# A change to a kernel

A Trainium2 kernel in raw Bass. Each change is traced through the code before it is run; then its result is given, and at the end why.

## The kernel

This version passes the check below.

~~~python
import concourse.bass as bass
from concourse import mybir
from contextlib import ExitStack
def metaformer_kernel(nc, x, ln0_g, ln0_b, ln1_g, ln1_b, ln2_g, ln2_b,
                      W_out, W_whiten, W_key, W_recep, W_value,
                      W_ffn, V_ffn, bn_gamma, bn_beta, out):
    f32, f32r, i32 = mybir.dt.float32, mybir.dt.float32r, mybir.dt.int32
    ALU, ACT, AX = mybir.AluOpType, mybir.ActivationFunctionType, mybir.AxisListType
    B, C, H, Wd = x.shape
    T = H * Wd
    N = 512
    NT = B * T // N
    TPB = T // N
    HB = W_key.shape[0] // C
    L = 32
    CPT = N // L
    NC = T // L
    BLK = N // C
    WARM = 14
    TOL = 2.0 ** -21
    G = 2
    GC = NC // G
    GT = TPB // G
    LN_EPS = 1e-5
    KAPPA = (1.0 + LN_EPS) ** -0.5
    EPS0 = LN_EPS * 1e-6 / (1.0 + LN_EPS)
    x_d = x.rearrange("b c h w -> b c (h w)")
    out_d = out.rearrange("b c h w -> b c (h w)")
    xp_d = nc.dram_tensor("x_prime", (C, NT * N), f32, kind="Internal").ap()
    wx_d = nc.dram_tensor("w_x", (C, NT * N), f32, kind="Internal").ap()
    ctx = ExitStack()
    with ctx:
        def sb(name, cols, dt=f32, rows=C):
            return ctx.enter_context(nc.sbuf_tensor(name, [rows, cols], dt))
        def sem(name):
            return ctx.enter_context(nc.semaphore(name))
        def sems(name, n):
            return [sem(f"{name}{i}") for i in range(n)]
        ident = sb("ident", C)
        center = sb("center", C)
        neg_half = sb("neg_half", BLK)
        vecs = sb("vecs", 8)
        g1, b1, g2, b2, gamma, beta = (vecs[:, k:k + 1] for k in range(2, 8))
        ln0_rows = sb("ln0_rows", 2 * N)
        g0_row, b0_row = ln0_rows[:, 0:N], ln0_rows[:, N:2 * N]
        hid_bias = sb("hid_bias", HB + 1)
        key_hi, key_lo = sb("key_hi", HB * C, f32r), sb("key_lo", HB * C, f32r)
        rec_hi, rec_lo = sb("rec_hi", C, f32r), sb("rec_lo", C, f32r)
        wf_T = sb("wf_T", C)
        value_T = sb("value_T", HB * C)
        small_T = sb("small_T", 4 * C)
        out_T, rec_T, ffn_T, V_T = (small_T[:, k * C:(k + 1) * C] for k in range(4))
        y2_hi, y2_lo = sb("y2_hi", N, f32r), sb("y2_lo", N, f32r)
        wx_even = sb("wx_even", T)
        arena = sb("arena", 44 * N)
        wx_buf = [wx_even[:, :], arena[:, 0:T]]
        arena_at = [0]
        def tile(n=1):
            at = arena_at[0]
            arena_at[0] += n
            return [arena[:, (at + k) * N:(at + k + 1) * N] for k in range(n)]
        x_in = tile(8)
        (xn,), (xg,), (u,) = (tile() for _ in range(3))
        t0, t1 = tile(2), tile(2)
        (sg,), (y1,), (gate,), (y2,) = (tile() for _ in range(4))
        xt = tile(4)
        relu = tile(HB)
        hid = tile(HB)
        recep = tile(2)
        (rkv,) = tile()
        xp = tile(2)
        (wn,) = tile()
        wx = tile(2)
        assert arena_at[0] <= 44
        stage = arena[:, T:T + 3 * 4 * N]
        LNS = ("0", "1", "2", "e")
        st = {k: sb(f"st{k}", BLK * 6) for k in LNS}
        mv = {k: sb(f"mv{k}", BLK * 2) for k in LNS}
        veps = {k: sb(f"veps{k}", BLK) for k in LNS}
        rs = {k: sb(f"rs{k}", BLK) for k in LNS}
        shift0 = sb("shift0", BLK)
        bn_parts = sb("bn_parts", NT * 6)
        bn_mv = sb("bn_mv", 2)
        bn_small = sb("bn_small", 3)
        bn_scale = sb("bn_scale", 1)
        bn_bias = sb("bn_bias", 1)
        warm_y = sb("warm_y", NC)
        start_y = sb("start_y", NC)
        pre = sb("pre", NC)
        diff = pre
        agree = sb("agree", B)
        agree_all = sb("agree_all", 1)
        agree_f = sb("agree_f", 1, rows=1)
        agree_i = sb("agree_i", 1, i32, rows=1)
        banks = [ctx.enter_context(nc.psum_tensor(f"bank{k}", [C, N], f32)) for k in range(8)]
        p_x, p_u, p_xp, p_wx, p_ha, p_hb, p_y2, p_kv = banks
        p_hid = (p_hb, p_ha, p_y2, p_hb)
        weights_in, pool_prep, dve_prep, pe_prep = (sem(n) for n in ("weights_in", "pool_prep", "dve_prep", "pe_prep"))
        x_loaded = sems("x_loaded", 8)
        xp_stored = sems("xp_stored", 2)
        wx_stored = sems("wx_stored", 2)
        var_ok = {k: sem(f"var{k}_ok") for k in LNS}
        mv_part = {k: sem(f"mv{k}_part") for k in LNS}
        aggr_turn = sem("aggr_turn")
        shift0_ok, u_ok, y2_ok, wn_ok, y2_lo_ok, rkv_ok, t1_ok, xt_ok, bn_ok = (
            sem(n) for n in ("shift0_ok", "u_ok", "y2_ok", "wn_ok", "y2_lo_ok", "rkv_ok", "t1_ok", "xt_ok", "bn_ok"))
        rs_ok = {k: sem(f"rs{k}_ok") for k in LNS}
        xg_ok, t0_ok, gate_ok, xp_ok = (sem(n) for n in ("xg_ok", "t0_ok", "gate_ok", "xp_ok"))
        hid_ok, sg_ok, y1_ok, xn_ok, y2_hi_ok, recep_ok, relu_ok, wx_ok = (
            sem(n) for n in ("hid_ok", "sg_ok", "y1_ok", "xn_ok", "y2_hi_ok", "recep_ok", "relu_ok", "wx_ok"))
        x_tr, t1_tr, xp_tr, u_tr, y2_tr, wn_tr = (
            sem(n) for n in ("x_tr", "t1_tr", "xp_tr", "u_tr", "y2_tr", "wn_tr"))
        att_mm, rec_mm, hid_mm, kva_mm, kv_mm, wx_mm = (
            sem(n) for n in ("att_mm", "rec_mm", "hid_mm", "kva_mm", "kv_mm", "wx_mm"))
        bn_dve, bn_pool, bn_ready = sem("bn_dve"), sem("bn_pool"), sem("bn_ready")
        wx_back = sems("wx_back", 2)
        stage_in = sems("stage_in", 3)
        stage_out = sems("stage_out", 3)
        z_mm, pre_ok, y_ok = sems("z_mm", G), sems("pre_ok", G), sems("y_ok", G)
        start_ok, added, checked, checked_part, flag_mm, flag_part, flag_ok = (
            sem(n) for n in ("start_ok", "added", "checked", "checked_part", "flag_mm", "flag_part", "flag_ok"))
        seq_in, seq_out, seq_free, seq_z, seq_pre, seq_y, seq_add, seq_zero = (
            sem(n) for n in ("seq_in", "seq_out", "seq_free", "seq_z", "seq_pre", "seq_y", "seq_add", "seq_zero"))
        PREP_DMAS = 8 + 2 * BLK + 7
        LAG = 7
        FIRST = LAG + 3
        LOOP_END = (NT - FIRST) // 8 * 8
        def phase1(eng, step):
            for i in range(FIRST):
                step(0, i)
            with eng.Fori(0, LOOP_END - 7, 8) as base:
                for m in range(FIRST, FIRST + 8):
                    step(base, m)
            for i in range(FIRST + LOOP_END, NT + LAG):
                step(0, i)
        def live(base, n):
            return not isinstance(base, int) or 0 <= base + n < NT
        def wait(eng, s, count):
            if not isinstance(count, int) or count > 0:
                eng.wait_ge(s, count)
        def ring(base, m, size, each=16):
            return base * (each // size) + each * (m // size + 1)
        seq_wx = wx_even[:, 0:B * N].rearrange("c (b n) -> c b n", b=B)
        seq_xp = wx_even[:, B * N:2 * B * N].rearrange("c (b n) -> c b n", b=B)
        seq_y_buf = start_y[:, 0:B]
        seq_pre_buf = pre[:, 0:B]
        def blocks(ap):
            return ap.rearrange("p (j c) -> p j c", c=C)
        def by_block(buf):
            return buf[:, :].rearrange("p (j k) -> p j k", j=BLK)
        def per_token(ap):
            return ap.unsqueeze(2).to_broadcast([C, BLK, C])
        def by_step(buf):
            return buf.rearrange("p (t s c) -> p t s c", s=L, c=CPT)
        def group_of(buf, g, s):
            return by_step(buf)[:, g * GT:(g + 1) * GT, bass.ds(s, 1), :].rearrange("p t s c -> p (t s) c")
        def cols(ap):
            return ap.rearrange("p (t c) -> p t c", c=CPT)
        block = ctx.enter_context(nc.Block())
        @block.sync
        def _(sp):
            for k, v in enumerate((ln0_g, ln0_b, ln1_g, ln1_b, ln2_g, ln2_b, bn_gamma, bn_beta)):
                sp.dma_start(vecs[:, k:k + 1], v.rearrange("(c o) -> c o", o=1)).then_inc(weights_in, 16)
            for k, v in enumerate((ln0_g, ln0_b)):
                for j in range(BLK):
                    at = k * N + j * C
                    sp.dma_start(ln0_rows[:, at:at + C], v.partition_broadcast(C)).then_inc(weights_in, 16)
            sp.dma_start(hid[0][:, :].rearrange("p (j c) -> p j c", c=C),
                         W_key.rearrange("(j p) c -> p j c", p=C)).then_inc(weights_in, 16)
            sp.dma_start(hid[1][:, :], W_value).then_inc(weights_in, 16)
            for k, w in enumerate((W_out, W_recep, W_ffn, V_ffn)):
                sp.dma_start(hid[2][:, k * C:(k + 1) * C], w).then_inc(weights_in, 16)
            sp.dma_start(hid[3][:, 0:C], W_whiten).then_inc(weights_in, 16)
            def load_and_store(b, base, m):
                if live(base, m - 8):
                    wait(sp, xt_ok, base + m - 7)
                if live(base, m):
                    col = (base + m - b * TPB) * N
                    sp.dma_start(x_in[m % 8], x_d[b, :, bass.ds(col, N)]).then_inc(x_loaded[m % 8], 16)
                if live(base, m - 10):
                    wait(sp, xp_ok, base + m - 9)
                    sp.dma_start(xp_d[:, bass.ds((base + m - 10) * N, N)], xp[m % 2]).then_inc(xp_stored[m % 2], 16)
                if live(base, m - 12):
                    wait(sp, wx_ok, base + m - 11)
                    sp.dma_start(wx_d[:, bass.ds((base + m - 12) * N, N)], wx[m % 2])\
                      .then_inc(wx_stored[m % 2], 16)
            for m in range(16):
                load_and_store(0, 0, m)
            for b in range(B):
                if b == 2:
                    for s in wx_stored:
                        sp.wait_ge(s, 16 * TPB // 2)
                    sp.dma_start(wx_buf[0], wx_d[:, 0:T]).then_inc(wx_back[0], 16)
                with sp.Fori(max(b * TPB, 16), (b + 1) * TPB - 7, 8) as base:
                    for m in range(8):
                        load_and_store(b, base, m)
            for m in range(NT, NT + 12):
                load_and_store(B - 1, 0, m)
            for s in xp_stored + wx_stored:
                sp.wait_ge(s, 16 * NT // 2)
            sp.wait_ge(bn_ok, NT)
            sp.dma_start(wx_buf[1], wx_d[:, T:2 * T]).then_inc(wx_back[1], 16)
            SW = 4 * N
            NS = NT // 4
            def stage_load(k):
                if k >= 3:
                    sp.wait_ge(stage_out[k % 3], 16 * (k // 3))
                sp.dma_start(stage[:, (k % 3) * SW:(k % 3 + 1) * SW], xp_d[:, k * SW:(k + 1) * SW])\
                  .then_inc(stage_in[k % 3], 16)
            stage_load(0)
            stage_load(1)
            for k in range(NS):
                if k + 2 < NS:
                    stage_load(k + 2)
                sp.wait_ge(added, 4 * (k + 1))
                b, col = k // (TPB // 4), k % (TPB // 4) * SW
                sp.dma_start(out_d[b, :, col:col + SW], stage[:, (k % 3) * SW:(k % 3 + 1) * SW])\
                  .then_inc(stage_out[k % 3], 16)
                if (k + 1) % (TPB // 4) == 0 and b + 2 < B:
                    sp.wait_ge(checked, b + 1)
                    sp.dma_start(wx_buf[b % 2], wx_d[:, (b + 2) * T:(b + 3) * T]).then_inc(wx_back[b % 2], 16)
            for s in range(3):
                sp.wait_ge(stage_out[s], 16 * ((NS - 1 - s) // 3 + 1))
            sp.wait_ge(flag_ok, 1)
            ok = sp.alloc_register("sp_ok")
            sp.reg_load(ok, agree_i[0:1, 0:1])
            with sp.If_eq(ok, 0):
                with sp.Fori(0, TPB) as t:
                    for dst, src in ((seq_wx, wx_d), (seq_xp, xp_d)):
                        sp.dma_start(dst, src.rearrange("c (b n) -> c b n", b=B)[:, :, bass.ds(t * N, N)])\
                          .then_inc(seq_in, 16)
                    sp.wait_ge(seq_add, (t + 1) * N)
                    sp.dma_start(out_d.rearrange("b c n -> c b n")[:, :, bass.ds(t * N, N)], seq_xp)\
                      .then_inc(seq_out, 16)
                    sp.wait_ge(seq_out, (t + 1) * 16)
                    sp.sem_inc(seq_free, 1)
            with sp.Else():
                sp.nop()
        @block.tensor
        def _(pe):
            pe.wait_ge(weights_in, 16 * PREP_DMAS)
            pe.wait_ge(pool_prep, 3)
            for j in range(HB):
                pe.transpose(p_x[:, j * C:(j + 1) * C], hid[0][:, j * C:(j + 1) * C], ident[:, :])
                pe.transpose(p_y2[:, j * C:(j + 1) * C], hid[1][:, j * C:(j + 1) * C], ident[:, :])
                mm = pe.transpose(p_xp[:, j * C:(j + 1) * C], hid[2][:, j * C:(j + 1) * C], ident[:, :])
            mm.then_inc(pe_prep, 1)
            pe.wait_ge(dve_prep, 5)
            pe.matmul(p_u[:, 0:C], center[:, :], ffn_T, start=True, stop=True)
            pe.matmul(p_ha[:, :], hid[3][:, 0:C], sg, start=True, stop=True)
            pe.matmul(p_hb[:, 0:C], hid[3][:, 0:C], rec_T, start=True, stop=True).then_inc(pe_prep, 1)
            pe.wait_ge(dve_prep, 10)
            for j in range(HB):
                pe.matmul(p_kv[:, j:j + 1], y1[:, j * C:(j + 1) * C], b2, start=True, stop=True)
            pe.matmul(p_kv[:, HB:HB + 1], gate[:, 0:C], b2, start=True, stop=True)
            pe.matmul(p_x[:, :], center[:, :], y2, start=True, stop=True)
            pe.matmul(p_y2[:, 0:C], center[:, :], u[:, 0:C], start=True, stop=True).then_inc(pe_prep, 1)
            pe.wait_ge(dve_prep, 15)
            def turn(bank, tile):
                for j in range(BLK):
                    mm = pe.transpose(bank[:, j * C:(j + 1) * C], tile[:, j * C:(j + 1) * C], ident[:, :])
                return mm
            def mm3(bank, hi, lo, m_hi, m_lo):
                pe.matmul(bank, lo, m_hi, start=True, stop=False)
                pe.matmul(bank, hi, m_lo, start=False, stop=False)
                return pe.matmul(bank, hi, m_hi, start=False, stop=True)
            def mm_tokens(bank, tile, weights):
                for j in range(BLK):
                    mm = pe.matmul(bank[:, j * C:(j + 1) * C], tile[:, j * C:(j + 1) * C], weights,
                                   start=True, stop=True)
                return mm
            def step(base, m):
                n0, n1, n2, n3, n4, n5, n6 = (m - k for k in range(7))
                def hidden(j):
                    mm3(p_hid[j][:, :], key_hi[:, j * C:(j + 1) * C], key_lo[:, j * C:(j + 1) * C],
                        y2_hi[:, :], y2_lo[:, :]).then_inc(hid_mm, 1)
                def value(second):
                    for j in range(2 * second, 2 * second + 2):
                        wait(pe, hid_ok, 4 * (base + n4) + j + 1)
                        mm = pe.matmul(p_kv[:, :], value_T[:, j * C:(j + 1) * C], hid[j],
                                       start=(j == 0), stop=(j == HB - 1))
                    mm.then_inc(kv_mm if second else kva_mm, 1)
                if live(base, n0):
                    wait(pe, x_loaded[n0 % 8], ring(base, n0, 8))
                    wait(pe, xn_ok, base + n0)
                    turn(p_x, x_in[n0 % 8]).then_inc(x_tr, 1)
                if live(base, n3):
                    wait(pe, y2_ok, base + n3 + 1)
                    wait(pe, relu_ok, 4 * (base + n3) - 1)
                    turn(p_y2, y2).then_inc(y2_tr, 1)
                if live(base, n2):
                    wait(pe, gate_ok, base + n2 + 1)
                    if not live(base, n1):
                        wait(pe, t1_ok, base + n2)
                    mm_tokens(p_u, gate, out_T).then_inc(att_mm, 1)
                if live(base, n4):
                    wait(pe, rkv_ok, base + n4)
                    value(0)
                if live(base, n5):
                    wait(pe, xp_ok, base + n5 + 1)
                    if live(base, n5 - 2):
                        wait(pe, wx_ok, base + n5 - 1)
                    else:
                        wait(pe, mv_part["e"], 2 * (base + n5) - 1)
                    turn(p_xp, xp[n5 % 2]).then_inc(xp_tr, 1)
                if live(base, n4):
                    value(1)
                if live(base, n3):
                    wait(pe, y2_hi_ok, base + n3 + 1)
                    wait(pe, y2_lo_ok, base + n3 + 1)
                    mm3(p_ha[:, :], rec_hi[:, :], rec_lo[:, :], y2_hi[:, :], y2_lo[:, :]).then_inc(rec_mm, 1)
                    wait(pe, relu_ok, 4 * (base + n3))
                    hidden(0)
                if live(base, n1):
                    wait(pe, u_ok, base + n1 + 1)
                    wait(pe, t1_ok, base + n1)
                    turn(p_u, u).then_inc(u_tr, 1)
                if live(base, n2):
                    wait(pe, t1_ok, base + n2 + 1)
                    if live(base, n6):
                        wait(pe, wn_ok, base + n6 + 1)
                    else:
                        wait(pe, xt_ok, base + n2)
                    turn(p_wx, t1[n2 % 2]).then_inc(t1_tr, 1)
                if live(base, n3):
                    wait(pe, recep_ok, base + n3 + 1)
                    hidden(1)
                    hidden(2)
                if live(base, n6):
                    wait(pe, wn_ok, base + n6 + 1)
                    if live(base, n5):
                        wait(pe, mv_part["e"], 2 * (base + n5) + 1)
                    else:
                        wait(pe, wx_ok, base + n6)
                    turn(p_xp, wn).then_inc(wn_tr, 1)
                if live(base, n3):
                    wait(pe, relu_ok, 4 * (base + n3) + 1)
                    hidden(3)
                if live(base, n5):
                    if live(base, n2):
                        wait(pe, xt_ok, base + n2 + 1)
                    mm_tokens(p_wx, xp[n5 % 2], wf_T[:, :]).then_inc(wx_mm, 1)
            phase1(pe, step)
            def v_y(g, y):
                pe.matmul(banks[g][:, 0:GC], V_T, y, start=True, stop=True).then_inc(z_mm[g], 1)
            pe.wait_ge(bn_ok, NT)
            for b in range(B):
                done = b * (WARM + L)
                with pe.Fori(1, WARM) as w:
                    for g in range(G):
                        pe.wait_ge(y_ok[g], w + done)
                        v_y(g, warm_y[:, g * GC:(g + 1) * GC])
                pe.wait_ge(start_ok, 2 * b + 2)
                for g in range(G):
                    v_y(g, start_y[:, g * GC:(g + 1) * GC])
                with pe.Fori(1, L) as s:
                    for g in range(G):
                        pe.wait_ge(y_ok[g], s + done + WARM)
                        v_y(g, group_of(wx_buf[b % 2], g, s - 1))
            pe.wait_ge(checked, B + 1)
            pe.transpose(banks[2][0:1, 0:C], agree_all[:, :], ident[:, :]).then_inc(flag_mm, 1)
            pe.wait_ge(flag_ok, 1)
            ok = pe.alloc_register("pe_ok")
            pe.reg_load(ok, agree_i[0:1, 0:1])
            with pe.If_eq(ok, 0):
                pe.wait_ge(seq_zero, 1)
                pe.matmul(banks[3][:, 0:B], V_T, seq_y_buf, start=True, stop=True).then_inc(seq_z, 1)
                with pe.Fori(1, T) as k:
                    pe.wait_ge(seq_y, k)
                    pe.matmul(banks[3][:, 0:B], V_T, seq_y_buf, start=True, stop=True).then_inc(seq_z, 1)
            with pe.Else():
                pe.nop()
        @block.vector
        def _(dve):
            dve.wait_ge(pool_prep, 3)
            dve.wait_ge(weights_in, 16 * PREP_DMAS)
            dve.tensor_scalar(center[:, :], ident[:, :], -1.0 / C, None, ALU.add).then_inc(dve_prep, 1)
            dve.tensor_scalar(g0_row, g0_row, KAPPA, None, ALU.mult).then_inc(dve_prep, 1)
            dve.wait_ge(pe_prep, 1)
            dve.tensor_copy(sg, p_x[:, :]).then_inc(dve_prep, 1)
            dve.tensor_scalar(value_T[:, :], p_y2[:, :], 2.0, None, ALU.mult).then_inc(dve_prep, 1)
            dve.tensor_copy(small_T[:, :], p_xp[:, :]).then_inc(dve_prep, 1)
            dve.wait_ge(pe_prep, 2)
            dve.tensor_copy(wf_T[:, :], p_u[:, 0:C]).then_inc(dve_prep, 1)
            dve.tensor_copy(y1, p_ha[:, :]).then_inc(dve_prep, 1)
            dve.tensor_copy(gate[:, 0:C], p_hb[:, 0:C]).then_inc(dve_prep, 1)
            dve.tensor_scalar(y2, p_ha[:, :], g2, None, ALU.mult).then_inc(dve_prep, 1)
            dve.tensor_scalar(u[:, 0:C], p_hb[:, 0:C], g2, None, ALU.mult).then_inc(dve_prep, 1)
            dve.wait_ge(pe_prep, 3)
            dve.tensor_copy(hid_bias[:, :], p_kv[:, 0:HB + 1]).then_inc(dve_prep, 1)
            dve.tensor_copy(key_hi[:, :], p_x[:, :]).then_inc(dve_prep, 1)
            dve.tensor_copy(rec_hi[:, :], p_y2[:, 0:C]).then_inc(dve_prep, 1)
            dve.wait_ge(dve_prep, 13)
            dve.tensor_tensor(key_lo[:, :], p_x[:, :], key_hi[:, :].bitcast(f32), ALU.subtract).then_inc(dve_prep, 1)
            dve.tensor_tensor(rec_lo[:, :], p_y2[:, 0:C], rec_hi[:, :].bitcast(f32), ALU.subtract).then_inc(dve_prep, 1)
            def sums(k, tile, base, n):
                wait(dve, mv_part[k], 2 * (base + n))
                for j in range(BLK):
                    s_ = dve.bn_stats(st[k][:, 6 * j:6 * j + 6], tile[:, j * C:(j + 1) * C])
                s_.then_inc(mv_part[k], 1)
            def mean_var(k, base, n):
                wait(dve, mv_part[k], 2 * (base + n) + 1)
                wait(dve, var_ok[k], base + n)
                dve.sem_inc(aggr_turn, 1)
                for j in range(BLK):
                    s_ = dve.bn_aggr(mv[k][:, 2 * j:2 * j + 2], st[k][:, 6 * j:6 * j + 6])
                s_.then_inc(mv_part[k], 1)
            def add_eps(k, eps, base, n):
                wait(dve, mv_part[k], 2 * (base + n) + 2)
                wait(dve, rs_ok[k], base + n)
                dve.tensor_scalar(veps[k][:, :], by_block(mv[k])[:, :, 1], eps, None, ALU.add).then_inc(var_ok[k], 1)
            def scale_tokens(dst, k, src):
                return dve.tensor_tensor(blocks(dst), blocks(src), per_token(rs[k][:, :]), ALU.mult)
            def step(base, m):
                n0, n1, n2, n3, n4, n5, n6, n7 = (m - k for k in range(8))
                if live(base, n0):
                    wait(dve, x_tr, base + n0 + 1)
                    sums("0", p_x, base, n0)
                    wait(dve, shift0_ok, base + n0)
                    mean_var("0", base, n0)
                    add_eps("0", EPS0, base, n0)
                if live(base, n2):
                    wait(dve, att_mm, base + n2 + 1)
                    wait(dve, t1_tr, base + n2 - 1)
                    wait(dve, y2_ok, base + n2 - 1)
                    dve.tensor_tensor(t1[n2 % 2], p_u[:, :], t0[n2 % 2], ALU.add).then_inc(t1_ok, 1)
                if live(base, n6):
                    wait(dve, rs_ok["e"], base + n6 + 1)
                    wait(dve, wx_mm, base + n6 + 1)
                    wait(dve, wn_tr, base + n6)
                    scale_tokens(wn, "e", p_wx[:, :]).then_inc(wn_ok, 1)
                if live(base, n0):
                    wait(dve, rs_ok["0"], base + n0 + 1)
                    wait(dve, xn_ok, base + n0)
                    dve.scalar_tensor_tensor(out=shift0[:, :], in0=by_block(mv["0"])[:, :, 0], scalar=-1.0,
                                             in1=rs["0"][:, :], op0=ALU.mult, op1=ALU.mult).then_inc(shift0_ok, 1)
                if live(base, n2):
                    wait(dve, t1_ok, base + n2 + 1)
                    sums("2", t1[n2 % 2], base, n2)
                if live(base, n3):
                    wait(dve, y2_hi_ok, base + n3 + 1)
                    wait(dve, hid_mm, 4 * (base + n3))
                    dve.tensor_tensor(y2_lo[:, :], p_y2[:, :], y2_hi[:, :].bitcast(f32), ALU.subtract)\
                       .then_inc(y2_lo_ok, 1)
                if live(base, n2):
                    mean_var("2", base, n2)
                if live(base, n1):
                    wait(dve, rs_ok["1"], base + n1 + 1)
                    wait(dve, u_tr, base + n1)
                    for j in range(BLK):
                        s_ = dve.tensor_scalar(u[:, j * C:(j + 1) * C], t0[n1 % 2][:, j * C:(j + 1) * C],
                                               mv["1"][:, 2 * j:2 * j + 1], rs["1"][:, j:j + 1],
                                               ALU.subtract, ALU.mult)
                    s_.then_inc(u_ok, 1)
                if live(base, n5):
                    wait(dve, xp_tr, base + n5 + 1)
                    sums("e", p_xp, base, n5)
                if live(base, n4):
                    wait(dve, kv_mm, base + n4 + 1)
                    wait(dve, recep_ok, base + n4 + 1)
                    wait(dve, xp_ok, base + n4)
                    dve.tensor_tensor(rkv, p_kv[:, :], recep[n4 % 2], ALU.mult).then_inc(rkv_ok, 1)
                if live(base, n2):
                    add_eps("2", LN_EPS, base, n2)
                if live(base, n5):
                    mean_var("e", base, n5)
                if live(base, n2):
                    wait(dve, t1_tr, base + n2 + 1)
                    wait(dve, xp_ok, base + n2 - 3)
                    dve.scalar_tensor_tensor(out=xt[n2 % 4], in0=p_wx[:, :], scalar=2.0, in1=x_in[n2 % 8],
                                             op0=ALU.mult, op1=ALU.add).then_inc(xt_ok, 1)
                if live(base, n0):
                    wait(dve, t0_ok, base + n0 + 1)
                    sums("1", t0[n0 % 2], base, n0)
                if live(base, n7):
                    wait(dve, wx_ok, base + n7 + 1)
                    dve.bn_stats(bn_parts[:, bass.ds((base + n7) * 6, 6)], wx[n7 % 2]).then_inc(bn_ok, 1)
                if live(base, n5):
                    add_eps("e", LN_EPS, base, n5)
                if live(base, n2):
                    wait(dve, rs_ok["2"], base + n2 + 1)
                    wait(dve, y2_tr, base + n2)
                    scale_tokens(y2, "2", t1[n2 % 2]).then_inc(y2_ok, 1)
                if live(base, n0):
                    wait(dve, u_ok, base + n0)
                    mean_var("1", base, n0)
                    add_eps("1", LN_EPS, base, n0)
            phase1(dve, step)
            dve.wait_ge(bn_ok, NT)
            dve.bn_aggr(bn_mv[:, :], bn_parts[:, :]).then_inc(bn_dve, 1)
            dve.wait_ge(bn_dve, 1)
            dve.tensor_scalar(bn_small[:, 0:1], bn_mv[:, 1:2], LN_EPS, None, ALU.add).then_inc(bn_dve, 1)
            dve.wait_ge(bn_pool, 1)
            dve.tensor_tensor(bn_scale[:, :], gamma, bn_small[:, 1:2], ALU.mult).then_inc(bn_dve, 1)
            dve.wait_ge(bn_dve, 3)
            dve.tensor_tensor(bn_small[:, 2:3], bn_mv[:, 0:1], bn_scale[:, :], ALU.mult).then_inc(bn_dve, 1)
            dve.wait_ge(bn_dve, 4)
            dve.tensor_tensor(bn_bias[:, :], beta, bn_small[:, 2:3], ALU.subtract).then_inc(bn_ready, 1)
            for b in range(B):
                buf = wx_buf[b % 2]
                done = b * (WARM - 1 + L)
                y_done = b * (WARM + L)
                def argument(g, s, count):
                    dve.wait_ge(z_mm[g], count)
                    dve.scalar_tensor_tensor(out=cols(pre[:, g * GC:(g + 1) * GC]), in0=group_of(buf, g, s),
                                             scalar=bn_scale[:, 0:1], in1=cols(banks[g][:, 0:GC]),
                                             op0=ALU.mult, op1=ALU.add).then_inc(pre_ok[g], 1)
                dve.wait_ge(bn_ready, 1)
                dve.wait_ge(wx_back[b % 2], 16 * (b // 2 + 1))
                with dve.Fori(1, WARM) as w:
                    for g in range(G):
                        argument(g, w + (L - WARM), w + done)
                for g in range(G):
                    dve.wait_ge(y_ok[g], y_done + WARM)
                dve.tensor_copy(start_y[:, 1:NC], warm_y[:, 0:NC - 1]).then_inc(start_ok, 1)
                dve.memset(start_y[:, 0:1], 0.0).then_inc(start_ok, 1)
                for g in range(G):
                    argument(g, 0, done + WARM)
                with dve.Fori(1, L) as s:
                    for g in range(G):
                        argument(g, s, s + done + WARM)
                for g in range(G):
                    dve.wait_ge(y_ok[g], y_done + WARM + L)
                dve.tensor_tensor(cols(diff[:, :]), by_step(buf)[:, :, L - 1, :], cols(warm_y[:, :]), ALU.subtract)\
                   .then_inc(checked_part, 1)
                dve.wait_ge(checked_part, 4 * b + 1)
                dve.tensor_tensor(diff[:, :], diff[:, :], diff[:, :], ALU.mult).then_inc(checked_part, 1)
                dve.wait_ge(checked_part, 4 * b + 2)
                dve.tensor_scalar(diff[:, :], diff[:, :], TOL * TOL, None, ALU.is_le).then_inc(checked_part, 1)
                dve.wait_ge(checked_part, 4 * b + 3)
                dve.tensor_reduce(agree[:, b:b + 1], diff[:, :], AX.X, ALU.min).then_inc(checked, 1)
                dve.wait_ge(checked, b + 1)
                dve.nop().then_inc(checked_part, 1)
            dve.tensor_reduce(agree_all[:, :], agree[:, :], AX.X, ALU.min).then_inc(checked, 1)
            dve.wait_ge(flag_mm, 1)
            dve.tensor_reduce(agree_f[:, :], banks[2][0:1, 0:C], AX.X, ALU.min).then_inc(flag_part, 1)
            dve.wait_ge(flag_part, 1)
            dve.tensor_copy(agree_i[:, :], agree_f[:, :]).then_inc(flag_ok, 1)
            dve.wait_ge(flag_ok, 1)
            ok = dve.alloc_register("dve_ok")
            dve.reg_load(ok, agree_i[0:1, 0:1])
            with dve.If_eq(ok, 0):
                dve.memset(seq_y_buf, 0.0).then_inc(seq_zero, 1)
                with dve.Fori(0, TPB) as t:
                    with dve.Fori(0, CPT) as c:
                        with dve.Fori(0, L) as s:
                            k = t * N + c * L + s
                            dve.wait_ge(seq_in, (t + 1) * 32)
                            dve.wait_ge(seq_z, k + 1)
                            dve.scalar_tensor_tensor(out=seq_pre_buf, in0=seq_wx[:, :, bass.ds(s * CPT + c, 1)]
                                                     .rearrange("p b o -> p (b o)"),
                                                     scalar=bn_scale[:, 0:1], in1=banks[3][:, 0:B],
                                                     op0=ALU.mult, op1=ALU.add).then_inc(seq_pre, 1)
                            dve.wait_ge(seq_y, k + 1)
                            at = seq_xp[:, :, bass.ds(c * L + s, 1)].rearrange("p b o -> p (b o)")
                            dve.tensor_tensor(at, at, seq_y_buf, ALU.add).then_inc(seq_add, 1)
            with dve.Else():
                dve.nop()
        @block.scalar
        def _(act):
            act.wait_ge(dve_prep, 15)
            def step(base, m):
                n0, n1, _, n3, _, _, n6 = (m - k for k in range(7))
                def relus(blocks_):
                    for j in blocks_:
                        wait(act, hid_mm, 4 * (base + n3) + j + 1)
                        wait(act, hid_ok, 4 * (base + n3) - 3 + j)
                        act.activation(relu[j], p_hid[j][:, :], ACT.Relu,
                                       bias=hid_bias[:, j:j + 1]).then_inc(relu_ok, 1)
                def squares(blocks_):
                    for j in blocks_:
                        wait(act, relu_ok, 4 * (base + n3) + j + 1)
                        wait(act, kva_mm if j < 2 else kv_mm, base + n3)
                        act.activation(hid[j], relu[j], ACT.Square).then_inc(hid_ok, 1)
                if live(base, n3):
                    wait(act, y2_tr, base + n3 + 1)
                    wait(act, hid_mm, 4 * (base + n3))
                    act.activation(y2_hi[:, :], p_y2[:, :], ACT.Copy).then_inc(y2_hi_ok, 1)
                if live(base, n0):
                    wait(act, shift0_ok, base + n0 + 1)
                    wait(act, xg_ok, base + n0)
                    for j in range(BLK):
                        s_ = act.activation(xn[:, j * C:(j + 1) * C], p_x[:, j * C:(j + 1) * C], ACT.Identity,
                                            bias=shift0[:, j:j + 1], scale=rs["0"][:, j:j + 1])
                    s_.then_inc(xn_ok, 1)
                if live(base, n3):
                    wait(act, rec_mm, base + n3 + 1)
                    wait(act, rkv_ok, base + n3 - 1)
                    act.activation(recep[n3 % 2], p_ha[:, :], ACT.Sigmoid, bias=hid_bias[:, HB:HB + 1])\
                       .then_inc(recep_ok, 1)
                    relus((0,))
                if live(base, n1):
                    wait(act, u_tr, base + n1 + 1)
                    wait(act, gate_ok, base + n1)
                    act.activation(sg, p_u[:, :], ACT.Sigmoid, bias=b1, scale=g1).then_inc(sg_ok, 1)
                    act.activation(y1, p_u[:, :], ACT.Identity, bias=b1, scale=g1).then_inc(y1_ok, 1)
                if live(base, n3):
                    relus((1, 2))
                if live(base, n6):
                    wait(act, wn_tr, base + n6 + 1)
                    wait(act, wx_stored[n6 % 2], ring(base, n6 - 2, 2))
                    wait(act, bn_ok, base + n6 - 1)
                    act.activation(wx[n6 % 2].rearrange("p (s c) -> p c s", c=CPT),
                                   p_xp[:, :].rearrange("p (c s) -> p c s", s=L), ACT.Copy).then_inc(wx_ok, 1)
                if live(base, n3):
                    squares((0, 1, 2))
                    relus((3,))
                    squares((3,))
            phase1(act, step)
            act.wait_ge(bn_ready, 1)
            for b in range(B):
                buf = wx_buf[b % 2]
                done = b * (WARM - 1 + L)
                def state(g, dst, count):
                    act.wait_ge(pre_ok[g], count)
                    act.activation(dst, cols(pre[:, g * GC:(g + 1) * GC]), ACT.Sigmoid, bias=bn_bias[:, 0:1])\
                       .then_inc(y_ok[g], 1)
                act.wait_ge(wx_back[b % 2], 16 * (b // 2 + 1))
                if b:
                    act.wait_ge(checked, b)
                for g in range(G):
                    act.activation(cols(warm_y[:, g * GC:(g + 1) * GC]), group_of(buf, g, L - WARM), ACT.Sigmoid,
                                   bias=bn_bias[:, 0:1], scale=bn_scale[:, 0:1]).then_inc(y_ok[g], 1)
                with act.Fori(1, WARM) as w:
                    for g in range(G):
                        state(g, cols(warm_y[:, g * GC:(g + 1) * GC]), w + done)
                for g in range(G):
                    state(g, group_of(buf, g, 0), done + WARM)
                with act.Fori(1, L) as s:
                    for g in range(G):
                        state(g, group_of(buf, g, s), s + done + WARM)
            act.wait_ge(flag_ok, 1)
            ok = act.alloc_register("act_ok")
            act.reg_load(ok, agree_i[0:1, 0:1])
            with act.If_eq(ok, 0):
                with act.Fori(0, T) as k:
                    act.wait_ge(seq_pre, k + 1)
                    act.activation(seq_y_buf, seq_pre_buf, ACT.Sigmoid, bias=bn_bias[:, 0:1]).then_inc(seq_y, 1)
            with act.Else():
                act.nop()
        @block.gpsimd
        def _(pool):
            pool.memset(ident[:, :], 0.0).then_inc(pool_prep, 1)
            pool.memset(neg_half[:, :], -0.5).then_inc(pool_prep, 1)
            pool.wait_ge(pool_prep, 2)
            pool.affine_select(out=ident[:, :], in_=ident[:, :], compare_op=ALU.not_equal, fill=1.0,
                               base=0, pattern=[[-1, C]], channel_multiplier=1).then_inc(pool_prep, 1)
            pool.wait_ge(dve_prep, 15)
            def inv_root(k, readers, base, n):
                wait(pool, var_ok[k], base + n + 1)
                for s_ in readers:
                    wait(pool, s_, base + n)
                pool.tensor_tensor(rs[k][:, :], veps[k][:, :], neg_half[:, :], ALU.pow).then_inc(rs_ok[k], 1)
            def step(base, m):
                n0, n1, n2, _, n4, n5 = (m - k for k in range(6))
                if live(base, n0):
                    inv_root("0", (xn_ok,), base, n0)
                if live(base, n1):
                    inv_root("1", (u_ok,), base, n1)
                if live(base, n0):
                    wait(pool, xn_ok, base + n0 + 1)
                    wait(pool, t0_ok, base + n0)
                    pool.tensor_tensor(xg, xn, g0_row, ALU.mult).then_inc(xg_ok, 1)
                    wait(pool, xg_ok, base + n0 + 1)
                    wait(pool, t1_ok, base + n0 - 1)
                    wait(pool, u_ok, base + n0 - 1)
                    pool.tensor_tensor(t0[n0 % 2], xg, b0_row, ALU.add).then_inc(t0_ok, 1)
                if live(base, n4):
                    wait(pool, rkv_ok, base + n4 + 1)
                    wait(pool, xt_ok, base + n4 + 1)
                    wait(pool, xp_stored[n4 % 2], ring(base, n4 - 2, 2))
                    wait(pool, wx_mm, base + n4 - 1)
                    pool.tensor_tensor(xp[n4 % 2], rkv, xt[n4 % 4], ALU.add).then_inc(xp_ok, 1)
                if live(base, n2):
                    inv_root("2", (y2_ok,), base, n2)
                if live(base, n1):
                    wait(pool, sg_ok, base + n1 + 1)
                    wait(pool, y1_ok, base + n1 + 1)
                    wait(pool, att_mm, base + n1)
                    pool.tensor_tensor(gate, y1, sg, ALU.mult).then_inc(gate_ok, 1)
                if live(base, n5):
                    inv_root("e", (wn_ok,), base, n5)
            phase1(pool, step)
            pool.wait_ge(bn_dve, 2)
            pool.tensor_tensor(bn_small[:, 1:2], bn_small[:, 0:1], neg_half[:, 0:1], ALU.pow).then_inc(bn_pool, 1)
            for b in range(B):
                for g in range(G):
                    pool.wait_ge(y_ok[g], (b + 1) * (WARM + L))
                for t in range(TPB):
                    k = (b * TPB + t) // 4
                    if t % 4 == 0:
                        pool.wait_ge(stage_in[k % 3], 16 * (k // 3 + 1))
                    at = stage[:, ((k % 3) * 4 + t % 4) * N:((k % 3) * 4 + t % 4 + 1) * N]\
                        .rearrange("p (c s) -> p c s", s=L)
                    pool.tensor_tensor(at, at, wx_buf[b % 2][:, t * N:(t + 1) * N]
                                       .rearrange("p (s c) -> p c s", c=CPT), ALU.add).then_inc(added, 1)
_INS = ['x', 'L0_conv_ln0_g', 'L0_conv_ln0_b', 'L0_conv_ln1_g', 'L0_conv_ln1_b', 'L0_conv_ln2_g',
        'L0_conv_ln2_b', 'L0_conv_W_out', 'L0_conv_W_whiten', 'L0_conv_W_key', 'L0_conv_W_recep',
        'L0_conv_W_value', 'L0_ffn_W', 'L0_ffn_V', 'L0_ffn_gamma', 'L0_ffn_beta']
def kernel(**inputs):
    import numpy as np
    import concourse.bacc as bacc
    from concourse.bass_utils import run_bass_kernel_spmd
    nc = bacc.Bacc("TRN2", target_bir_lowering=False, num_devices=1)
    arrays, args = {}, []
    for name in _INS:
        a = np.ascontiguousarray(inputs[name])
        arrays[f"in_{name}"] = a
        args.append(nc.dram_tensor(f"in_{name}", a.shape, mybir.dt.from_np(a.dtype), kind="ExternalInput").ap())
    out = nc.dram_tensor("out", arrays["in_x"].shape, mybir.dt.float32, kind="ExternalOutput")
    metaformer_kernel(nc, *args, out.ap())
    r = run_bass_kernel_spmd(nc, [arrays], core_ids=[0])
    return r.results[0]["out"]
~~~

## The check

Each version is built for the chip and then run in the instruction-level simulator with its race detector on. The run must end, and the outputs must be finite and agree with the reference within bounds. A version can fail by a data race, a semaphore race, a deadlock, NaN or inf, wrong values, a read of memory that it has not written, or a refusal by the build. The simulator fills memory that was never written with NaN and refuses most reads of bytes that still belong to an earlier tile.

## Change 1, to the kernel above

~~~diff
--- before.py
+++ after.py
@@ -12,13 +12,13 @@
     NT = B * T // N
     TPB = T // N
     HB = W_key.shape[0] // C
-    L = 32
+    L = 16
     CPT = N // L
     NC = T // L
     BLK = N // C
     WARM = 14
     TOL = 2.0 ** -21
-    G = 2
+    G = 4
     GC = NC // G
     GT = TPB // G
     LN_EPS = 1e-5
@@ -73,6 +73,7 @@
         wx = tile(2)
         assert arena_at[0] <= 44
         stage = arena[:, T:T + 3 * 4 * N]
+        last_xp, last_y = wx_buf[(B - 2) % 2], wx_buf[(B - 1) % 2]
         LNS = ("0", "1", "2", "e")
         st = {k: sb(f"st{k}", BLK * 6) for k in LNS}
         mv = {k: sb(f"mv{k}", BLK * 2) for k in LNS}
@@ -84,10 +85,10 @@
         bn_small = sb("bn_small", 3)
         bn_scale = sb("bn_scale", 1)
         bn_bias = sb("bn_bias", 1)
-        warm_y = sb("warm_y", NC)
+        warm_y = [sb(f"warm_y{k}", NC) for k in range(2)]
         start_y = sb("start_y", NC)
         pre = sb("pre", NC)
-        diff = pre
+        diff = sb("diff", NC)
         agree = sb("agree", B)
         agree_all = sb("agree_all", 1)
         agree_f = sb("agree_f", 1, rows=1)
@@ -117,10 +118,15 @@
         stage_in = sems("stage_in", 3)
         stage_out = sems("stage_out", 3)
         z_mm, pre_ok, y_ok = sems("z_mm", G), sems("pre_ok", G), sems("y_ok", G)
-        start_ok, added, checked, checked_part, flag_mm, flag_part, flag_ok = (
-            sem(n) for n in ("start_ok", "added", "checked", "checked_part", "flag_mm", "flag_part", "flag_ok"))
+        start_ok, added, checked, checked_part, agreed, flag_mm, flag_part, flag_ok = (
+            sem(n) for n in ("start_ok", "added", "checked", "checked_part", "agreed", "flag_mm", "flag_part", "flag_ok"))
+        last_xp_in, last_dve, last_pool, last_out = (
+            sem(n) for n in ("last_xp_in", "last_dve", "last_pool", "last_out"))
         seq_in, seq_out, seq_free, seq_z, seq_pre, seq_y, seq_add, seq_zero = (
             sem(n) for n in ("seq_in", "seq_out", "seq_free", "seq_z", "seq_pre", "seq_y", "seq_add", "seq_zero"))
+        STAGE = 4
+        STAGES = TPB // STAGE
+        DVE_TILES = STAGE - 1
         PREP_DMAS = 8 + 2 * BLK + 7
         LAG = 7
         FIRST = LAG + 3
@@ -154,6 +160,12 @@
             return buf.rearrange("p (t s c) -> p t s c", s=L, c=CPT)
         def group_of(buf, g, s):
             return by_step(buf)[:, g * GT:(g + 1) * GT, bass.ds(s, 1), :].rearrange("p t s c -> p (t s) c")
+        def wx_in(b):
+            return 16 if b < 2 else 16 + 16 * STAGES * (b // 2)
+        def add_last(eng, t, done):
+            at = last_xp[:, t * N:(t + 1) * N].rearrange("p (c s) -> p c s", s=L)
+            eng.tensor_tensor(at, at, last_y[:, t * N:(t + 1) * N].rearrange("p (s c) -> p c s", c=CPT), ALU.add)\
+               .then_inc(done, 1)
         def cols(ap):
             return ap.rearrange("p (t c) -> p t c", c=CPT)
         block = ctx.enter_context(nc.Block())
@@ -200,8 +212,8 @@
                 sp.wait_ge(s, 16 * NT // 2)
             sp.wait_ge(bn_ok, NT)
             sp.dma_start(wx_buf[1], wx_d[:, T:2 * T]).then_inc(wx_back[1], 16)
-            SW = 4 * N
-            NS = NT // 4
+            SW = STAGE * N
+            NS = (B - 1) * STAGES
             def stage_load(k):
                 if k >= 3:
                     sp.wait_ge(stage_out[k % 3], 16 * (k // 3))
@@ -210,17 +222,25 @@
             stage_load(0)
             stage_load(1)
             for k in range(NS):
+                b, at = k // STAGES, k % STAGES * SW
                 if k + 2 < NS:
                     stage_load(k + 2)
-                sp.wait_ge(added, 4 * (k + 1))
-                b, col = k // (TPB // 4), k % (TPB // 4) * SW
-                sp.dma_start(out_d[b, :, col:col + SW], stage[:, (k % 3) * SW:(k % 3 + 1) * SW])\
+                sp.wait_ge(added, STAGE * (k + 1))
+                sp.dma_start(out_d[b, :, at:at + SW], stage[:, (k % 3) * SW:(k % 3 + 1) * SW])\
                   .then_inc(stage_out[k % 3], 16)
-                if (k + 1) % (TPB // 4) == 0 and b + 2 < B:
-                    sp.wait_ge(checked, b + 1)
-                    sp.dma_start(wx_buf[b % 2], wx_d[:, (b + 2) * T:(b + 3) * T]).then_inc(wx_back[b % 2], 16)
+                free = wx_buf[b % 2][:, at:at + SW]
+                if b + 2 < B:
+                    sp.dma_start(free, wx_d[:, (b + 2) * T + at:(b + 2) * T + at + SW]).then_inc(wx_back[b % 2], 16)
+                elif b + 2 == B:
+                    sp.dma_start(free, xp_d[:, (B - 1) * T + at:(B - 1) * T + at + SW]).then_inc(last_xp_in, 16)
+            for k in range(STAGES):
+                sp.wait_ge(last_dve, DVE_TILES * (k + 1))
+                sp.wait_ge(last_pool, (STAGE - DVE_TILES) * (k + 1))
+                sp.dma_start(out_d[B - 1, :, k * SW:(k + 1) * SW], last_xp[:, k * SW:(k + 1) * SW])\
+                  .then_inc(last_out, 16)
             for s in range(3):
                 sp.wait_ge(stage_out[s], 16 * ((NS - 1 - s) // 3 + 1))
+            sp.wait_ge(last_out, 16 * STAGES)
             sp.wait_ge(flag_ok, 1)
             ok = sp.alloc_register("sp_ok")
             sp.reg_load(ok, agree_i[0:1, 0:1])
@@ -349,7 +369,7 @@
                 with pe.Fori(1, WARM) as w:
                     for g in range(G):
                         pe.wait_ge(y_ok[g], w + done)
-                        v_y(g, warm_y[:, g * GC:(g + 1) * GC])
+                        v_y(g, warm_y[b % 2][:, g * GC:(g + 1) * GC])
                 pe.wait_ge(start_ok, 2 * b + 2)
                 for g in range(G):
                     v_y(g, start_y[:, g * GC:(g + 1) * GC])
@@ -357,7 +377,7 @@
                     for g in range(G):
                         pe.wait_ge(y_ok[g], s + done + WARM)
                         v_y(g, group_of(wx_buf[b % 2], g, s - 1))
-            pe.wait_ge(checked, B + 1)
+            pe.wait_ge(agreed, B + 1)
             pe.transpose(banks[2][0:1, 0:C], agree_all[:, :], ident[:, :]).then_inc(flag_mm, 1)
             pe.wait_ge(flag_ok, 1)
             ok = pe.alloc_register("pe_ok")
@@ -496,6 +516,9 @@
             dve.tensor_tensor(bn_small[:, 2:3], bn_mv[:, 0:1], bn_scale[:, :], ALU.mult).then_inc(bn_dve, 1)
             dve.wait_ge(bn_dve, 4)
             dve.tensor_tensor(bn_bias[:, :], beta, bn_small[:, 2:3], ALU.subtract).then_inc(bn_ready, 1)
+            def all_agree(b):
+                dve.wait_ge(checked, b + 1)
+                dve.tensor_reduce(agree[:, b:b + 1], diff[:, :], AX.X, ALU.min).then_inc(agreed, 1)
             for b in range(B):
                 buf = wx_buf[b % 2]
                 done = b * (WARM - 1 + L)
@@ -506,32 +529,30 @@
                                              scalar=bn_scale[:, 0:1], in1=cols(banks[g][:, 0:GC]),
                                              op0=ALU.mult, op1=ALU.add).then_inc(pre_ok[g], 1)
                 dve.wait_ge(bn_ready, 1)
-                dve.wait_ge(wx_back[b % 2], 16 * (b // 2 + 1))
+                dve.wait_ge(wx_back[b % 2], wx_in(b))
                 with dve.Fori(1, WARM) as w:
                     for g in range(G):
                         argument(g, w + (L - WARM), w + done)
                 for g in range(G):
                     dve.wait_ge(y_ok[g], y_done + WARM)
-                dve.tensor_copy(start_y[:, 1:NC], warm_y[:, 0:NC - 1]).then_inc(start_ok, 1)
+                dve.tensor_copy(start_y[:, 1:NC], warm_y[b % 2][:, 0:NC - 1]).then_inc(start_ok, 1)
                 dve.memset(start_y[:, 0:1], 0.0).then_inc(start_ok, 1)
                 for g in range(G):
                     argument(g, 0, done + WARM)
                 with dve.Fori(1, L) as s:
                     for g in range(G):
                         argument(g, s, s + done + WARM)
-                for g in range(G):
-                    dve.wait_ge(y_ok[g], y_done + WARM + L)
-                dve.tensor_tensor(cols(diff[:, :]), by_step(buf)[:, :, L - 1, :], cols(warm_y[:, :]), ALU.subtract)\
-                   .then_inc(checked_part, 1)
-                dve.wait_ge(checked_part, 4 * b + 1)
-                dve.tensor_tensor(diff[:, :], diff[:, :], diff[:, :], ALU.mult).then_inc(checked_part, 1)
-                dve.wait_ge(checked_part, 4 * b + 2)
-                dve.tensor_scalar(diff[:, :], diff[:, :], TOL * TOL, None, ALU.is_le).then_inc(checked_part, 1)
-                dve.wait_ge(checked_part, 4 * b + 3)
-                dve.tensor_reduce(agree[:, b:b + 1], diff[:, :], AX.X, ALU.min).then_inc(checked, 1)
-                dve.wait_ge(checked, b + 1)
-                dve.nop().then_inc(checked_part, 1)
-            dve.tensor_reduce(agree_all[:, :], agree[:, :], AX.X, ALU.min).then_inc(checked, 1)
+                if b:
+                    all_agree(b - 1)
+            for g in range(G):
+                dve.wait_ge(y_ok[g], B * (WARM + L))
+            dve.wait_ge(last_xp_in, 16 * STAGES)
+            for k in range(STAGES):
+                for t in range(DVE_TILES):
+                    add_last(dve, k * STAGE + t, last_dve)
+            all_agree(B - 1)
+            dve.wait_ge(agreed, B)
+            dve.tensor_reduce(agree_all[:, :], agree[:, :], AX.X, ALU.min).then_inc(agreed, 1)
             dve.wait_ge(flag_mm, 1)
             dve.tensor_reduce(agree_f[:, :], banks[2][0:1, 0:C], AX.X, ALU.min).then_inc(flag_part, 1)
             dve.wait_ge(flag_part, 1)
@@ -615,15 +636,15 @@
                     act.wait_ge(pre_ok[g], count)
                     act.activation(dst, cols(pre[:, g * GC:(g + 1) * GC]), ACT.Sigmoid, bias=bn_bias[:, 0:1])\
                        .then_inc(y_ok[g], 1)
-                act.wait_ge(wx_back[b % 2], 16 * (b // 2 + 1))
-                if b:
-                    act.wait_ge(checked, b)
+                act.wait_ge(wx_back[b % 2], wx_in(b))
+                if b > 1:
+                    act.wait_ge(checked, b - 1)
                 for g in range(G):
-                    act.activation(cols(warm_y[:, g * GC:(g + 1) * GC]), group_of(buf, g, L - WARM), ACT.Sigmoid,
+                    act.activation(cols(warm_y[b % 2][:, g * GC:(g + 1) * GC]), group_of(buf, g, L - WARM), ACT.Sigmoid,
                                    bias=bn_bias[:, 0:1], scale=bn_scale[:, 0:1]).then_inc(y_ok[g], 1)
                 with act.Fori(1, WARM) as w:
                     for g in range(G):
-                        state(g, cols(warm_y[:, g * GC:(g + 1) * GC]), w + done)
+                        state(g, cols(warm_y[b % 2][:, g * GC:(g + 1) * GC]), w + done)
                 for g in range(G):
                     state(g, group_of(buf, g, 0), done + WARM)
                 with act.Fori(1, L) as s:
@@ -683,17 +704,33 @@
             phase1(pool, step)
             pool.wait_ge(bn_dve, 2)
             pool.tensor_tensor(bn_small[:, 1:2], bn_small[:, 0:1], neg_half[:, 0:1], ALU.pow).then_inc(bn_pool, 1)
+            def check(b):
+                if b:
+                    pool.wait_ge(agreed, b)
+                pool.tensor_tensor(cols(diff[:, :]), by_step(wx_buf[b % 2])[:, :, L - 1, :], cols(warm_y[b % 2][:, :]),
+                                   ALU.subtract).then_inc(checked_part, 1)
+                pool.wait_ge(checked_part, 2 * b + 1)
+                pool.tensor_tensor(diff[:, :], diff[:, :], diff[:, :], ALU.mult).then_inc(checked_part, 1)
+                pool.wait_ge(checked_part, 2 * b + 2)
+                pool.tensor_scalar(diff[:, :], diff[:, :], TOL * TOL, None, ALU.is_le).then_inc(checked, 1)
             for b in range(B):
                 for g in range(G):
                     pool.wait_ge(y_ok[g], (b + 1) * (WARM + L))
-                for t in range(TPB):
-                    k = (b * TPB + t) // 4
-                    if t % 4 == 0:
-                        pool.wait_ge(stage_in[k % 3], 16 * (k // 3 + 1))
-                    at = stage[:, ((k % 3) * 4 + t % 4) * N:((k % 3) * 4 + t % 4 + 1) * N]\
-                        .rearrange("p (c s) -> p c s", s=L)
-                    pool.tensor_tensor(at, at, wx_buf[b % 2][:, t * N:(t + 1) * N]
-                                       .rearrange("p (s c) -> p c s", c=CPT), ALU.add).then_inc(added, 1)
+                if b < B - 1:
+                    check(b)
+                    for t in range(TPB):
+                        k = (b * TPB + t) // STAGE
+                        if t % STAGE == 0:
+                            pool.wait_ge(stage_in[k % 3], 16 * (k // 3 + 1))
+                        at = (k % 3 * STAGE + t % STAGE) * N
+                        xp_ = stage[:, at:at + N].rearrange("p (c s) -> p c s", s=L)
+                        pool.tensor_tensor(xp_, xp_, wx_buf[b % 2][:, t * N:(t + 1) * N]
+                                           .rearrange("p (s c) -> p c s", c=CPT), ALU.add).then_inc(added, 1)
+            pool.wait_ge(last_xp_in, 16 * STAGES)
+            for k in range(STAGES):
+                for t in range(DVE_TILES, STAGE):
+                    add_last(pool, k * STAGE + t, last_pool)
+            check(B - 1)
 _INS = ['x', 'L0_conv_ln0_g', 'L0_conv_ln0_b', 'L0_conv_ln1_g', 'L0_conv_ln1_b', 'L0_conv_ln2_g',
         'L0_conv_ln2_b', 'L0_conv_W_out', 'L0_conv_W_whiten', 'L0_conv_W_key', 'L0_conv_W_recep',
         'L0_conv_W_value', 'L0_ffn_W', 'L0_ffn_V', 'L0_ffn_gamma', 'L0_ffn_beta']
~~~

### Trace

1. Hunks in order.
- `L` 32→16 and `G` 2→4 change `CPT`, `NC`, `GT` and bring in banks 2 and 3.
- `last_xp` and `last_y` alias `wx_buf`. `warm_y` becomes two buffers and `diff` gets its own.
- New semaphores are `agreed`, `last_xp_in`, `last_dve`, `last_pool` and `last_out`. New constants are `STAGE`, `STAGES` and `DVE_TILES`.
- Helpers `wx_in` and `add_last` are added.
- SP reloads `wx_buf` in pieces, loads the last x' there, and stores the last batch from it.
- PE reads `warm_y[b % 2]` and waits on `agreed`.
- DVE loses the three check ops, gains `all_agree`, and adds three of every four last tiles.
- ACT waits `checked, b - 1` only for b > 1.
- Pool gains `check` and the remaining last tiles.

2. Shapes. The input sizes are not printed. `stage = arena[:, T:T + 12N]` inside 44·512 columns bounds T at 16384, so T=16384, C=128, B=4 is taken as the working case. Then TPB=32, CPT=32, NC=1024, GC=256, GT=8 and STAGES=8. A group output is 256 fp32, half a 2 KiB bank. `group_of` gives 8×32=256 columns, which matches. The warm indices are 2, then w+2 = 3..15, all below L=16.

3. Does SBUF still fit? wx_even is 65536 bytes and the arena 90112. Weights, rows and y2 pairs ahead of them come to 19012. The st/mv/veps/rs/shift group is 656, bn_parts is 3072, and the five NC buffers take 5·4096=20480. The total is near 198.9 KB against about 213 KB usable (208 KiB). It fits by more than 13 KiB. Semaphores, counted by list, come to 105, under the 256 on the core, of which some are reserved.

4. Are banks 2 and 3 free when phase 2 first writes them? `p_xp` is last read by ACT's Copy into `wx`, then wx_ok, bn_stats and bn_ok. `p_wx` is last read by `scale_tokens(wn...)`, whose wn_ok PE awaits before wn_tr, which precedes wx_ok. PE holds at `pe.wait_ge(bn_ok, NT)`, so both are drained.

5. Recurrence counts. ACT increments y_ok[g] 1+13+1+15=30=WARM+L per batch. PE increments z_mm 13+1+15=29=WARM-1+L, as does DVE's pre_ok. First trip, b=0, w=1: PE waits y_ok 1, DVE z_mm 1, ACT pre_ok 1. s=0 uses z count 14. s=15 uses z 29, and PE waits y_ok 29 for it. Batch 1, w=1: PE waits 31, which requires all 30 earlier ACT operations, each after DVE's read of that bank. No bank is written while it is being read.

6. Could `start_y` or `pre` be overwritten early? DVE awaits y_ok y_done+14 for all four groups before copying. PE then awaits start_ok 2b+2. PE's previous reads of start_y are behind z_mm counts that DVE consumed. Each `pre` rewrite follows z_mm, hence the y_ok of the previous read. `diff` no longer shares those bytes.

7. Two `warm_y` buffers. ACT at b=2 rewrites buffer 0 and waits checked ≥ 1. That increment is the last op of `check(0)`, and its subtraction was awaited through checked_part 1. At b=3 it waits 2, that is check(1). The DVE start copy and PE reads of the same buffer lie behind start_ok and z_mm of batch b-2.

8. `diff` crosses Pool and DVE. check(0) takes checked_part 1 and 2, then checked 1. DVE runs `all_agree(0)` at the end of batch 1 and makes agreed 1. Pool's check(1) waits agreed 1 before overwriting diff. At the end check(3) waits agreed 3, set by all_agree(2) inside DVE batch 3. Then all_agree(3) waits checked 4 and agreed becomes 4. The awaited final reduce makes 5=B+1, PE's value. Consecutive Pool ops through `diff` carry semaphore waits between them.

9. Piecewise reload. Batch 0, k=0: SP waits added 4, then overwrites columns 0:2048 of wx_buf[0]. Is anything else still reading there? Pool ran `check(0)` before these adds, and its one wx_buf read was awaited. Pool had waited 30 on all four y_ok, so PE, DVE and ACT are finished with the buffer. Pool completion counts cover all cores, so added ≥ 4 means the four adds read their bytes. The middle trip k=12 (b=1, at=8192) writes the same offset of wx_buf[1] after added 52, with the same ordering.

10. wx_back values. Buffer 0 receives 16 first, then 8·16 for batch 2. `wx_in(2)`=16+128=144, and wx_in(3)=144 on the other buffer. Several DMAs share the semaphore, and the Trainium skill's DMA page warns that a partial count does not say which bytes landed. Here the wait is for the complete total of all issued loads, so nothing can fill in for a missing engine. `last_xp_in` is likewise awaited only at 128.

11. Last batch. For k=16..23, b=2=B-2, SP loads x' of batch 3 into wx_buf[0], which is `last_xp`. `last_y` is wx_buf[1], batch 3's buffer. DVE adds tiles 4k..4k+2 and Pool adds 4k+3, disjoint columns. Both wait for y_ok 120 and last_xp_in 128. SP waits 3(k+1) and k+1. At k=7 these are 24 and 8, exactly the totals. check(3) only reads last_y. The views [p, 32, 16] agree in both orders.

12. Staging end: NS=24. Each slot is stored 8 times, and (23-s)//3+1=8 for s=0,1,2. `stage_load(k + 2)` waits for slot (k-1)%3, stored one trip earlier.

13. Any cycle? Batch 2's data needs Pool's batch 0 adds. Those need y_ok 30, check(0) with no agreed wait, and stage loads issued earlier by SP. Pool's check(1) needs DVE all_agree(0), which needs checked 1, already produced. DVE's wait for last_xp_in needs Pool's batch 2 adds, and check(2) before them needs agreed 2 from DVE's own batch 2. Pool's check(3) follows add_last and needs agreed 3, earlier in DVE order than DVE's final wait on checked 4. Every chain ends.

14. Operands. Pool now runs subtract, mult and `is_le` on SBUF fp32 only, with no PSUM. The Trainium skill does not list Pool's comparison set for tensor_scalar, and nothing printed forbids it. Pool's affine_select and pow already run.

15. Accuracy. WARM stays 14, and the check compares 14 steps from a cold start with the full trajectory at index 15 at the same tolerance. The fallback indexes with `s * CPT + c` and `c * L + s`, so it follows L. SP's part of it starts after last_out and stage_out are complete. More chunks only add samples to the test.

16. Weighing. No fault was found. The riskiest access is the piecewise overwrite of `wx_buf[b % 2]` without the old wait on `checked`. It is closed by `sp.wait_ge(added, STAGE * (k + 1))` together with `check(b)` preceding the adds. The remaining doubt is Pool's `is_le` legality and the unprinted shapes. The forecast is a pass.

Verdict before the run: it passes the check (chance of passing: 85 in 100).

### Result

The version passed the check.

## Why change 1 passed

A near version failed with a semaphore race:

~~~text
SemaphoreRace: DVE (I-6288) waits for semaphore $193 last_xp_in >= 16, which can be met by SP (I-979) (incremented it to 16) and also by SP (I-979) (incremented it to 16), SP (I-984) (incremented it to 32), SP (I-989) (incremented it to 48), SP (I-994) (incremented it to 64), SP (I-999) (incremented it to 80), SP (I-1010) (incremented it to 128): on hardware the wait may pass after either.
~~~

From that version to this one:

~~~diff
--- before.py
+++ after.py
@@ -547,6 +547,6 @@
             for g in range(G):
                 dve.wait_ge(y_ok[g], B * (WARM + L))
+            dve.wait_ge(last_xp_in, 16 * STAGES)
             for k in range(STAGES):
-                dve.wait_ge(last_xp_in, 16 * (k + 1))
                 for t in range(DVE_TILES):
                     add_last(dve, k * STAGE + t, last_dve)
@@ -727,6 +727,6 @@
                         pool.tensor_tensor(xp_, xp_, wx_buf[b % 2][:, t * N:(t + 1) * N]
                                            .rearrange("p (s c) -> p c s", c=CPT), ALU.add).then_inc(added, 1)
+            pool.wait_ge(last_xp_in, 16 * STAGES)
             for k in range(STAGES):
-                pool.wait_ge(last_xp_in, 16 * (k + 1))
                 for t in range(DVE_TILES, STAGE):
                     add_last(pool, k * STAGE + t, last_pool)
~~~

The place where this could most easily have broken is the last batch. SP issues eight loads with `sp.dma_start(free, xp_d[...]).then_inc(last_xp_in, 16)` and does not wait for one before issuing the next. The waits between the loads are on `added` and `stage_out`, never on `last_xp_in`, so several can be in flight on one semaphore.

By the Trainium skill's DMA page, a DMA's 16 engines finish independently. A value below the total of the loads in flight together therefore does not tell which bytes landed. `dve.wait_ge(last_xp_in, 16 * STAGES)` and its Pool twin ask for 128, which is every increment there is. Only all eight loads complete can meet that.

The near version waited `16 * (k + 1)` inside the loop. The message names its first trip: DVE waiting for 16, which SP (I-979) can meet alone or a set that reaches the load taking the count to 128. On a chip `add_last` could then read `last_xp` columns that had not landed. The Pool wait had the same form, though the message names only DVE. The chip outcome was not run.

The reloads on `wx_back` obey the same rule. `wx_in(2)` and `wx_in(3)` are 144, the complete total, and the early wait for 16 has a single load outstanding, because the reload pieces are issued only after `added`, which follows `y_ok` at 30 for buffer 0 and at 60 for buffer 1.

The trace in hindsight. The forecast was right. Step 10 decided it: it cited the shared-semaphore rule, counted `wx_in(2)`=16+128=144 and noted that `last_xp_in` is "awaited only at 128". Step 16 named another access as the riskiest, the reload without the old `checked` wait, which step 9 had closed. Recounted, one clause of step 5 is too wide: of the 30 ACT operations of batch 0, the first reads `wx_buf` directly and follows no DVE read of the bank. The other 29 do, the last among them, so its conclusion stands. The sizes in step 2 were assumed; the message's increment to 128 agrees with STAGES=8. The pass settles for the build and the simulator the doubt in step 14 about Pool's `is_le`, and nothing about it on a chip.

To carry over. When one load is split into several DMAs on one semaphore, check that every wait asks for the full total of all loads that can be in flight together, since a partial count does not show which piece has landed.
